# A change to a kernel

A Trainium2 kernel in raw Bass. Each change is traced through the code before it is run; then its result is given, and at the end why.

## The inputs

From the reference program:

~~~python
kernel_name = 'mk_adj_resnorm_d4_adj_r2_6dda3e'
~~~

The reference program's inputs, by name, type and shape:

~~~text
x: float32 [8, 1024, 128]
adj: int32 [8, 1024, 1024]
L0_gnn_W_a: float32 [128, 128]
L0_gnn_bias: float32 [1, 128]
L1_gnn_W: float32 [128, 128]
L1_gnn_b: float32 [128]
L1_gnn_a: float32 [64, 1]
L2_gnn_W: float32 [128, 128]
L2_gnn_a: float32 [256, 1]
L3_gnn_W: float32 [128, 128]
L3_gnn_a: float32 [256, 1]
~~~

## The kernel

This version passes the check below. Parts that the changes do not touch are left out, as marked.

~~~python
import concourse.bass as bass
from concourse import mybir
from concourse.alu_op_type import AluOpType as ALU
from contextlib import ExitStack
F32 = mybir.dt.float32
BF16 = mybir.dt.bfloat16
I32 = mybir.dt.int32
ACT = mybir.ActivationFunctionType
AX = mybir.AxisListType
MAXIMUM = bass.bass_isa.ReduceOp.max
class Signal:
    def __init__(self, semaphore, per_round):
        self.sem, self.per_round = semaphore, per_round
    def at(self, rnd, k):
        return self.sem, rnd * self.per_round + k + 1
def graph_attention_stack(nc, x_in, adj_in, w0_in, bias0_in, w1_in, b1_in, a1_in, w2_in, a2_in, w3_in, a3_in, out):
    B, N, F = x_in.shape
    P = 128
    NT = N // P
    HALF = 512
    SLOTS = 2
    ROUNDS = B // SLOTS
# ... lines 23 to 25 left out
    MASKED = -float(2 ** 53)
    HEADS = {1: 4, 2: 1, 3: 1}
    DH = {l: F // HEADS[l] for l in HEADS}
    W = {0: w0_in, 1: w1_in, 2: w2_in, 3: w3_in}
    UNITS = [(1, s, h) for s in range(SLOTS) for h in range(HEADS[1])] + [(l, s, 0) for l in (2, 3) for s in range(SLOTS)]
    NU = len(UNITS)
    PREPS = [(l, s) for l in (1, 2, 3) for s in range(SLOTS)]
    NU1 = SLOTS * HEADS[1]
# ... lines 34 to 38 left out
    C1 = DH[1] + 1
    PARTS = 3
    BLOCKS_PER_BANK = 3
    x_v = x_in.rearrange("b (t p) f -> b p t f", p=P)
    out_v = out.rearrange("b (t p) f -> b p t f", p=P)
    adj_v = adj_in.rearrange("b (t p) m -> b t p m", p=P)
    ctx = ExitStack()
    with ctx:
        def sb(name, shape, dt=F32):
            return ctx.enter_context(nc.sbuf_tensor(name, shape, dt))
# ... lines 49 to 61 left out
        minus_half = sb("minus_half", [P, NT])
# ... lines 63 to 68 left out
        v1 = [sb(f"v1_{s}", [P, NT, PARTS, HEADS[1], 2 * C1], BF16) for s in range(SLOTS)]
        v = [v1[s][:, :, :, :, :].rearrange("p t a k c -> p (t a k c)")[:, 0:NT * 2 * (F + 1)].bitcast(F32).rearrange("p (t c) -> p t c", t=NT)
             for s in range(SLOTS)]
        v_rest = [sb(f"v_rest{i}", [P, NT, HEADS[1], C1]) for i in range(2)]
# ... lines 73 to 78 left out
        tmp = [sb(f"tmp{s}", [P, NT, F]) for s in range(SLOTS)]
# ... lines 80 to 87 left out
        top = sb("top", [P, NL0])
# ... lines 89 to 94 left out
        h_mean = [sb(f"h_mean{s}", [P, F]) for s in range(SLOTS)]
# ... lines 96 to 101 left out
        e_w = [sb(f"e_w{s}", [P, NT, 4]) for s in range(SLOTS)]
        d_w = [sb(f"d_w{s}", [P, NT, 4]) for s in range(SLOTS)]
        den = [sb(f"den{i}", [P, NT]) for i in range(2)]
# ... lines 105 to 110 stand in the diff
        scores_ps = [banks(0, 2), banks(2, 2)]
        probT_ps = banks(4, 2)
        av_ps = ps[:, 6, 0:F]
        maskT_ps = ps[:, 7, :].bitcast(BF16)
        prep_ps = {p: banks(0, 2) if p == (1, 0) else banks(6, 2) for p in PREPS}
        PREP_BANKS = {(1, 0): (2, 3, 7), (1, 1): (6, 7, 4), (2, 0): (6, 7, 4), (2, 1): (2, 3, 5), (3, 0): (0, 1, 4), (3, 1): (2, 3, 5)}
        UNIT_BANKS = {u: (0, 1) if u % 2 == 0 else (2, 3) for u in range(NU1)}
        UNIT_BANKS |= {u: (0, 1, 4) if u % 2 == 0 else (2, 3, 5) for u in range(NU1, NU)}
        PER_BANK = {1: 4, 2: 3, 3: 3}
        COLS = {1: 2 * C1, 2: F + 1, 3: F + 1}
        LINK_BANKS = (4, 5)
        LINK_GROUPS = [(0, 3, 4), (3, 3, 5), (6, 2, 4)]
        def unit_block(u, it):
            l = UNITS[u][0]
            b, i = divmod(it, PER_BANK[l])
            return ps[:, UNIT_BANKS[u][b], i * COLS[l]:(i + 1) * COLS[l]]
# ... lines 127 to 134 left out
        def bank_groups(u):
            l = UNITS[u][0]
            for b, first in enumerate(range(0, NT, PER_BANK[l])):
                n = min(PER_BANK[l], NT - first)
                yield first, n, ps[:, UNIT_BANKS[u][b], 0:n * COLS[l]].rearrange("p (t c) -> p t c", c=COLS[l])
# ... lines 140 to 142 left out
        def signal(name, per_round):
            primed.append(Signal(sem(name), per_round))
            return primed[-1]
        weights_in, zeroed, iota_done = sem("weights_in"), sem("zeroed"), sem("iota_done")
# ... lines 147 to 153 stand in the diff
        xT_done = signal("xT_done", SLOTS + len(PREPS))
        xT_made = signal("xT_made", SLOTS + len(PREPS))
        xw_done = signal("xw_done", SLOTS)
# ... lines 157 to 165 left out
        h_done = signal("h_done", len(PREPS))
        h_made = signal("h_made", 2 * SLOTS)
        mean_made = signal("mean_made", len(PREPS))
# ... lines 169 to 174 left out
        rows_done = signal("rows_done", len(PREPS))
        rows_read = signal("rows_read", len(PREPS))
        g_wide_made = signal("g_wide_made", NU1)
        g_spread = signal("g_spread", len(PREPS) - SLOTS)
        signs_made = signal("signs_made", NU1 * NT)
        compared_made = signal("compared_made", NU1 * NT)
        compared_used = signal("compared_used", NU1 * NT)
        links_done = signal("links_done", 2 * SLOTS)
        links_made = signal("links_made", 2 * SLOTS)
        product_made = signal("product_made", 2 * SLOTS)
        high_made = signal("high_made", 2 * SLOTS)
        rest_made = signal("rest_made", 2 * SLOTS)
        middle_made = signal("middle_made", 2 * SLOTS)
        v1_made = signal("v1_made", 2 * SLOTS)
# ... lines 189 to 194 stand in the diff
        x_raised = signal("x_raised", 3 * SLOTS)
        z_exp = signal("z_exp", 3 * SLOTS)
# ... lines 197 to 224 stand in the diff
                  + prepare(2, 1)[:3] + tiles("weights", 8, 3, 6) + tiles("weigh", 8, 3, 6) + prepare(2, 1)[3:]
                  + tiles("weights", 8, 6, 8) + tiles("weigh", 8, 6, 8)
                  + tiles("weights", 9, 0, 8) + tiles("weigh", 9, 0, 8)
                  + [("read", 8), ("exp_z", 2, 0), ("residual", 2, 0), ("norm", 2, 0)] + prepare(3, 0)
                  + [("read", 9), ("exp_z", 2, 1), ("residual", 2, 1)] + tiles("weights", 10, 0, 2) + tiles("weigh", 10, 0, 2)
                  + [("norm", 2, 1)] + prepare(3, 1)[:3] + tiles("weights", 10, 2, 5) + tiles("weigh", 10, 2, 5) + prepare(3, 1)[3:]
                  + tiles("weights", 10, 5, 8) + tiles("weigh", 10, 5, 8)
# ... lines 232 to 238 stand in the diff
                sp.sem_inc(s.sem, 1)
            for l in W:
                sp.dma_start(w[l][:, 0:F], W[l]).then_inc(weights_in, 16)
            sp.dma_start(bias0[:, :], bias0_in.broadcast_to([P, F])).then_inc(weights_in, 16)
            sp.dma_start(b1[:, :], b1_in.rearrange("(a f) -> a f", a=1).broadcast_to([P, F])).then_inc(weights_in, 16)
            sp.dma_start(b1_col[:, :], b1_in.rearrange("(f a) -> f a", a=1)).then_inc(weights_in, 16)
            sp.wait_ge(zeroed, 1)
            D1 = DH[1]
            for k in range(HEADS[1]):
                rows = slice(k * D1, (k + 1) * D1)
                sp.dma_start(a_row[1][rows, k * D1:k * D1 + 1], a1_in[0:D1, :]).then_inc(weights_in, 16)
                sp.dma_start(a_col[1][rows, k:k + 1], a1_in[D1:2 * D1, :]).then_inc(weights_in, 16)
            sp.dma_start(a_col[2][:, :], a2_in[0:F, :]).then_inc(weights_in, 16)
            sp.dma_start(a_row[2][:, :], a2_in[F:2 * F, :]).then_inc(weights_in, 16)
# ... lines 253 to 268 stand in the diff
            T = nc.tensor
            pe.wait_ge(weights_in, 16 * WEIGHT_DMAS)
            pe.wait_ge(iota_done, 3)
# ... lines 272 to 287 left out
            with pe.Fori(0, ROUNDS) as rnd:
                def scores(n):
                    s, it = divmod(n, NT)
# ... lines 291 to 325 left out
                def prep_transpose(l, s):
                    i = PREPS.index((l, s))
                    pe.wait_ge(*x_made.at(rnd, 2 * (l - 1) + s + 1))
# ... lines 329 to 338 left out
                def prep_features(l, s):
# ... lines 340 to 346 left out
                    else:
                        pe.wait_ge(*unit_read.at(rnd, (None, None, None, NU1, NU1 + 1, NU1 + 2)[i]))
                    for first, n, dst in prep_groups(l, s):
                        for k in range(n):
                            last = T.matmul(dst[:, k, :], xT[s][:, (first + k) * P:(first + k + 1) * P], w[l][:, :], start=True, stop=True)
                    pe.wait_ge(*x_sum_made.at(rnd, i + 1))
                    T.matmul(mean_block(l, s), x_sum_wide[s][:, :], w[l][:, 0:F], start=True, stop=True).then_inc(h_done.sem, 1)
                def prep_rows(l, s):
                    i = PREPS.index((l, s))
# ... lines 356 to 358 left out
                        pe.wait_ge(*(h_made if l == 1 else v_made).at(rnd, 2 if l == 1 else 1))
                        if l == 2:
                            pe.wait_ge(*h_made.at(rnd, 3))
# ... lines 362 to 374 stand in the diff
                                for part in range(PARTS):
# ... lines 376 to 383 stand in the diff
                        pe.wait_ge(*unit_read.at(rnd, u - 1))
                    elif u == 1:
                        pe.wait_ge(*top_made.at(rnd, NL0))
                    for jt in range(NT):
                        q = u * NT + jt
                        pe.wait_ge(*compared_made.at(rnd, q + 1))
                        for it in range(NT):
                            for part in range(PARTS):
                                first = jt == 0 and part == 0 and it % PER_BANK[1] == 0
                                last = T.matmul(unit_block(u, it), compared[:, q % CRING, it * P:(it + 1) * P], v1[s][:, jt, part, k, :],
                                                start=first, stop=(jt == NT - 1 and part == PARTS - 1), skip_group_check=True)
                        last.then_inc(compared_used.sem, 1)
                        for f, a in after.get(jt, []):
                            f(*a)
                def weigh(u, jt):
                    l, s, k = UNITS[u]
                    if jt == 0:
                        pe.wait_ge(*v_made.at(rnd, u - NU1 + 1))
                        if l == 2:
                            pe.wait_ge(*h_made.at(rnd, SLOTS + s + 1))
                        pe.wait_ge(*mean_made.at(rnd, PREPS.index((l, s)) + 1))
                        if u == NU1:
                            pe.wait_ge(*unit_read.at(rnd, NU1 - 1))
# ... lines 407 to 409 left out
                    for it in range(NT):
                        first = jt == 0 and it % PER_BANK[l] == 0
# ... lines 412 to 414 left out
                for s in range(SLOTS):
                    pe.wait_ge(*x_in_done[s].at(rnd, 16))
                    if s == 0:
                        pe.wait_ge(*unit_read.at(rnd, 0))
# ... lines 419 to 424 left out
                for n in range(NL0 + 3):
# ... lines 426 to 428 left out
                    if 2 <= n < NL0 + 2:
                        transpose_probs(n - 2)
                    if n >= 3:
# ... lines 432 to 447 stand in the diff
                        steps[name](*args)
        @block.vector
        def _(dve):
            V = nc.vector
# ... lines 452 to 455 left out
            V.memset(minus_half[:, :], -0.5).then_inc(zeroed, 1)
            dve.wait_ge(weights_in, 16 * WEIGHT_DMAS)
            dve.wait_ge(zeroed, 1)
            V.tensor_scalar(b1_wide, ones[:, :], b1_col[:, 0:1], None, ALU.mult).then_inc(setup_dve, 1)
# ... lines 460 to 469 left out
            with dve.Fori(0, ROUNDS) as rnd:
                steps = [0]
                def chained(instruction):
                    steps[0] += 1
                    instruction.then_inc(dve_step.sem, 1)
                    dve.wait_ge(*dve_step.at(rnd, steps[0]))
                def make_mask(n):
# ... lines 477 to 480 left out
                    V.tensor_scalar(mask[:, n % MRING, :], raw[:, n % 2, :], 0.0, MASKED, ALU.is_le, ALU.mult).then_inc(mask_made.sem, 1)
                def row_top(n):
# ... lines 483 to 487 left out
                    V.tensor_scalar(neg_top[:, n:n + 1], top[:, n:n + 1], -1.0, None, ALU.mult).then_inc(top_made.sem, 1)
                def normalise0(n):
# ... lines 490 to 492 left out
                    V.scalar_tensor_tensor(out=z[n // NT][:, n % NT, :], in0=av_ps, scalar=inv_total[:, n:n + 1], in1=bias0[:, :],
                                           op0=ALU.mult, op1=ALU.add).then_inc(z0_made.sem, 1)
                def residual(l, s):
# ... lines 496 to 498 left out
                    else:
                        dve.wait_ge(*x_raised.at(rnd, SLOTS * (l - 1) + s + 1))
                    if l > 1:
                        dve.wait_ge(*unit_read.at(rnd, UNITS.index((l, s, 0)) + 1))
# ... lines 503 to 505 left out
                    else:
                        chained(V.scalar_tensor_tensor(out=x[s][:, :, :], in0=z[s][:, :, :], scalar=0.0, in1=x[s][:, :, :], op0=ALU.max, op1=ALU.add))
                        dve.wait_ge(*z_exp.at(rnd, EXP_INDEX[l, s] + 1))
                        if l == 0:
                            chained(V.tensor_scalar(tmp[s][:, :, :], tmp[s][:, :, :], 1.0, -1.0, ALU.min, ALU.add))
                            chained(V.tensor_tensor(x[s][:, :, :], tmp[s][:, :, :], x[s][:, :, :], ALU.add))
                        else:
                            chained(V.scalar_tensor_tensor(out=x[s][:, :, :], in0=tmp[s][:, :, :], scalar=1.0, in1=x[s][:, :, :], op0=ALU.min, op1=ALU.add))
                    for it in range(NT):
                        last = V.bn_stats(stats[s][:, it, :], x[s][:, it, :])
                    chained(last)
                    dve.sem_inc(dve_passed, 1)
                    for it in range(NT):
# ... lines 519 to 524 stand in the diff
                    last.then_inc(x_made.sem, 1)
                def terms(l, s):
                    i, H = PREPS.index((l, s)), HEADS[l]
                    dve.wait_ge(*h_done.at(rnd, i + 1))
                    for first, n, src in prep_groups(l, s):
                        if l == 1:
                            last = V.tensor_tensor(t[s][:, first:first + n, :], src[:, :, F:F + 2 * H], b1_t[:, :].rearrange("p (a h) -> p a h", a=1).broadcast_to([P, n, 2 * H]), ALU.add)
                        else:
                            last = V.tensor_copy(t[s][:, first:first + n, 0:1], src[:, :, F:F + 1])
                    chained(last)
                    V.tensor_reduce(t_top[s][:, 0:H], t[s][:, :, 0:H].rearrange("p t h -> p h t"), AX.X, ALU.max).then_inc(t_made.sem, 1)
                    if l == 1:
                        for first, n, src in prep_groups(l, s):
                            last = V.tensor_tensor(h[s][:, first:first + n, :], src[:, :, 0:F], b1[:, :].rearrange("p (a f) -> p a f", a=1).broadcast_to([P, n, F]), ALU.add)
                        last.then_inc(h_made.sem, 1)
                        dve.wait_ge(*h_made.at(rnd, s + 1))
                def mean(l, s):
                    i = PREPS.index((l, s))
                    dve.wait_ge(*h_done.at(rnd, i + 1))
                    if l == 1:
                        made = V.scalar_tensor_tensor(out=h_mean[s][:, :], in0=mean_block(l, s), scalar=1.0 / N, in1=b1[:, :], op0=ALU.mult, op1=ALU.add)
# ... lines 546 to 551 stand in the diff
                    wide_max = t_max[s][:, 0:H].rearrange("p (a h) -> p a h", a=1).broadcast_to([P, NT, H])
                    if l == 1:
                        chained(V.tensor_tensor(t_off[s][:, :, H:2 * H], t[s][:, :, H:2 * H], wide_max, ALU.add))
                        V.tensor_scalar(t_off[s][:, :, H:2 * H], t_off[s][:, :, H:2 * H], 0.0, None, ALU.max)
                    V.tensor_tensor(t_off[s][:, :, 0:H], t[s][:, :, 0:H], wide_max, ALU.subtract).then_inc(t_off_made.sem, 1)
                def values(l, s):
                    i = PREPS.index((l, s))
                    dve.wait_ge(*ed_made.at(rnd, i + 1))
                    if l == 1:
                        h4 = h[s][:, :, :].rearrange("p t (k d) -> p t k d", k=HEADS[1])
                        for i, weight in enumerate((ed_w[s], d_w[s])):
                            if s == 1:
                                dve.wait_ge(*v1_made.at(rnd, i + 1))
                            V.tensor_copy(v_rest[i][:, :, :, DH[1]:C1], weight[:, :, :].rearrange("p t (k a) -> p t k a", a=1))
                            V.tensor_tensor(v_rest[i][:, :, :, 0:DH[1]], h4,
                                            weight[:, :, :].rearrange("p t (k a) -> p t k a", a=1).broadcast_to([P, NT, HEADS[1], DH[1]]),
                                            ALU.mult).then_inc(product_made.sem, 1)
                        return
                    for first, n, src in prep_groups(l, s):
                        V.tensor_tensor(v[s][:, first:first + n, 0:F], src[:, :, 0:F], d_w[s][:, first:first + n, 0:1].broadcast_to([P, n, F]), ALU.mult)
                    V.tensor_copy(v[s][:, :, F:F + 1], d_w[s][:, :, 0:1]).then_inc(v_made.sem, 1)
                def read1(u):
# ... lines 574 to 583 left out
                    last.then_inc(unit_read.sem, 1)
                    dve.wait_ge(*unit_read.at(rnd, u + 1))
                    chained(V.scalar_tensor_tensor(out=den[0][:, :], in0=empty[s][:, :], scalar=float(N), in1=merged[:, :, DH[1]], op0=ALU.mult, op1=ALU.add))
                    chained(V.reciprocal(den[0][:, :], den[0][:, :]))
                    z_part = V.tensor_tensor(z[s][:, :, k * DH[1]:(k + 1) * DH[1]], merged[:, :, 0:DH[1]],
                                             den[0][:, :].rearrange("p (t a) -> p t a", a=1).broadcast_to([P, NT, DH[1]]), ALU.mult)
                    if k == HEADS[1] - 1:
                        z_part.then_inc(z1_made.sem, 1)
                def read(u):
                    l, s, k = UNITS[u]
                    if l == 1:
                        return read1(u)
                    dve.wait_ge(*weights_used.at(rnd, (u - NU1 + 1) * NT))
                    sums = den[u % 2]
                    for first, n, src in bank_groups(u):
# ... lines 599 to 610 stand in the diff
                        dve.wait_ge(*g_spread.at(rnd, u - NU1 + 1))
                        dve.wait_ge(*ed_made.at(rnd, PREPS.index((l, s)) + 1))
                    q = (u - NU1) * NT + jt
                    if q >= RING:
                        dve.wait_ge(*weights_used.at(rnd, q - RING + 1))
                    elif q >= RING - CRING // 2:
                        dve.wait_ge(*compared_used.at(rnd, NU1 * NT))
                    elif q < SRING // 2:
# ... lines 619 to 625 stand in the diff
                    if n + 1 < NL0:
                        make_mask(n + 1)
                    if n < NL0:
# ... lines 629 to 631 left out
                    for name, *args in L0_TAIL.get(n, []):
                        if name in TAIL_STEPS:
                            TAIL_STEPS[name](*args)
                for u in range(NU1):
                    l, s, k = UNITS[u]
# ... lines 637 to 656 left out
        def _(act):
            S = nc.scalar
            with act.Fori(0, ROUNDS) as rnd:
                def copy_xT(i, s, src):
                    act.wait_ge(*xT_done.at(rnd, i + 1))
                    if i < SLOTS:
                        act.wait_ge(*weights_used.at(rnd, 0))
                        S.activation(xT[s][:, :], src, ACT.Copy).then_inc(xT_made.sem, 1)
                    else:
                        S.activation(xT[s][:, :], src, ACT.Copy, accum_out=x_sum[s][:, 0:1]).then_inc(xT_made.sem, 1)
                        act.wait_ge(*xT_made.at(rnd, i + 1))
                        S.activation(x_sum_wide[s][:, :], ones[:, :], ACT.Copy, scale=x_sum[s][:, 0:1]).then_inc(x_sum_made.sem, 1)
                def copy_adjT(n):
                    act.wait_ge(*maskT_done.at(rnd, n + 1))
                    s, it = divmod(n, NT)
                    S.activation(adjT[s][:, :, it * P:(it + 1) * P], maskT_ps.rearrange("p (t i) -> p t i", t=NT), ACT.Copy,
                                 bias=1.0, scale=-1.0 / MASKED).then_inc(adjT_made.sem, 1)
                def positive(n):
# ... lines 675 to 677 left out
                    S.activation(pos[n % 2], scores_ps[n % 2], ACT.Relu, scale=1.0 / SLOPE0 - 1.0).then_inc(pos_made.sem, 1)
                def exponential(n):
# ... lines 680 to 682 left out
                    S.activation(prob[n % 2], pos[n % 2], ACT.Exp, bias=neg_top[:, n:n + 1], accum_out=total[:, n:n + 1]).then_inc(prob_made.sem, 1)
                def copy_probT(n):
                    act.wait_ge(*probT_done.at(rnd, n + 1))
# ... lines 686 to 696 stand in the diff
                def offsets(l, s):
                    act.wait_ge(*t_off_made.at(rnd, PREPS.index((l, s)) + 1))
                    H = HEADS[l]
                    if l == 1:
                        S.activation(ed_w[s][:, :, 0:H], t_off[s][:, :, 0:H], ACT.Exp)
                    else:
                        S.activation(e_w[s][:, :, 0:H], t_off[s][:, :, 0:H], ACT.Exp, scale=1.0 - SLOPE)
# ... lines 704 to 715 stand in the diff
                        for first, n, src in prep_groups(l, s):
                            last = S.activation(h[s][:, first:first + n, :], src[:, :, 0:F], ACT.Copy, bias=-1.0)
                        last.then_inc(h_made.sem, 1)
                def spread(l, s):
                    i = PREPS.index((l, s))
                    act.wait_ge(*rows_done.at(rnd, i + 1))
                    if l == 1:
                        act.wait_ge(*g_wide_made.at(rnd, HEADS[1] * s))
                        S.activation(g_rows[:, :], prep_ps[l, s], ACT.Identity, bias=b1_s[:, 0:1]).then_inc(rows_read.sem, 1)
                    else:
                        u = UNITS.index((l, s, 0))
                        act.wait_ge(*t_max_made.at(rnd, i + 1))
                        if u - GRING < NU1:
                            act.wait_ge(*signs_made.at(rnd, (u - GRING + 1) * NT))
                        else:
                            act.wait_ge(*weights_made.at(rnd, (u - GRING - NU1 + 1) * NT))
                        S.activation(g_wide[:, u % GRING, :], prep_ps[l, s], ACT.Relu, bias=t_max[s][:, 0:1]).then_inc(rows_read.sem, 1)
                        act.wait_ge(*rows_read.at(rnd, i + 1))
                        S.activation(g_wide[:, u % GRING, :], g_wide[:, u % GRING, :], ACT.Exp, scale=-(1.0 - SLOPE)).then_inc(g_spread.sem, 1)
                def sign(u, jt):
# ... lines 736 to 744 left out
                    S.activation(signs[:, q % SRING, :], g_wide[:, u % GRING, :], ACT.Sign, bias=t[s][:, jt, k:k + 1]).then_inc(signs_made.sem, 1)
                def copy_links(s, half):
                    act.wait_ge(*links_done.at(rnd, 2 * s + half + 1))
                    if s == 1 and half == 0:
                        act.wait_ge(*unit_read.at(rnd, HEADS[1]))
# ... lines 750 to 756 stand in the diff
                    act.wait_ge(*xw_done.at(rnd, s + 1))
                    S.activation(h[s][:, :, :], banks(4 + 2 * s, 2).rearrange("p (t f) -> p t f", f=F), ACT.Copy, scale=SLOPE0).then_inc(xw_made.sem, 1)
                for n in range(NL0 + 3):
# ... lines 760 to 767 left out
                    for name, *args in L0_TAIL.get(n, []):
                        if name in TAIL_STEPS:
                            TAIL_STEPS[name](*args)
# ... lines 771 to 778 stand in the diff
                for name, *args in FINISH:
                    if name in TAIL_STEPS:
                        TAIL_STEPS[name](*args)
        @block.gpsimd
        def _(pool):
            G = nc.gpsimd
            G.memset(ident[:, :], 0.0)
            G.memset(identb[:, :], 0.0).then_inc(iota_done, 1)
            pool.wait_ge(iota_done, 1)
            G.affine_select(out=ident[:, :], in_=ident[:, :], compare_op=ALU.not_equal, fill=1.0, base=0, pattern=[[-1, P]],
                            channel_multiplier=1).then_inc(iota_done, 1)
            G.affine_select(out=identb[:, :], in_=identb[:, :], compare_op=ALU.not_equal, fill=1.0, base=0, pattern=[[-1, P]],
                            channel_multiplier=1).then_inc(iota_done, 1)
            with pool.Fori(0, ROUNDS) as rnd:
                steps = [0]
                def chained(instruction):
                    steps[0] += 1
                    instruction.then_inc(pool_step.sem, 1)
                    pool.wait_ge(*pool_step.at(rnd, steps[0]))
                def top(l, s):
                    pool.wait_ge(*t_made.at(rnd, PREPS.index((l, s)) + 1))
                    pool.sem_inc(pool_passed, 1)
                    H = HEADS[l]
                    G.partition_all_reduce(t_max[s][:, 0:H], t_top[s][:, 0:H], P, MAXIMUM).then_inc(t_max_made.sem, 1)
                    pool.wait_ge(*t_max_made.at(rnd, PREPS.index((l, s)) + 1))
                    pool.sem_inc(pool_passed, 1)
                def wide(u):
                    l, s, k = UNITS[u]
                    pool.wait_ge(*g_wide_made.at(rnd, u))
                    pool.wait_ge(*rows_read.at(rnd, PREPS.index((l, s)) + 1))
                    if u >= GRING:
                        pool.wait_ge(*signs_made.at(rnd, (u - GRING + 1) * NT))
                    pool.sem_inc(pool_passed, 1)
                    G.partition_broadcast(g_wide[:, u % GRING, :], g_rows[k * DH[1]:k * DH[1] + 1, :]).then_inc(g_wide_made.sem, 1)
                    pool.wait_ge(*g_wide_made.at(rnd, u + 1))
# ... lines 814 to 829 stand in the diff
                    pool.sem_inc(pool_passed, 1)
                def residual(l, s):
# ... lines 832 to 853 stand in the diff
                            TAIL_STEPS[name](*args)
                for u in range(NU1):
                    for jt in sorted(TAIL[u]):
                        for name, *args in TAIL[u][jt]:
                            if name in TAIL_STEPS:
                                TAIL_STEPS[name](*args)
                for name, *args in FINISH:
                    if name in TAIL_STEPS:
                        TAIL_STEPS[name](*args)
                assert steps[0] == POOL_STEPS, steps[0]
# ... lines 864 to 880 left out
~~~

## The check

Each version is built for the chip and then run in the instruction-level simulator with its race detector on. The run must end, and the outputs must be finite and agree with the reference within bounds. A version can fail by a data race, a semaphore race, a deadlock, NaN or inf, wrong values, a read of memory that it has not written, or a refusal by the build. The simulator fills memory that was never written with NaN and refuses most reads of bytes that still belong to an earlier tile.

## Change 1, to the kernel above

~~~diff
--- before.py
+++ after.py
@@ -105,6 +105,8 @@
         stats = [sb(f"stats{s}", [P, NT, 6]) for s in range(SLOTS)]
         mean_var = [sb(f"mean_var{s}", [P, NT, 2]) for s in range(SLOTS)]
         rstd = [sb(f"rstd{s}", [P, NT]) for s in range(SLOTS)]
+        shift = [sb(f"shift{s}", [P, NT]) for s in range(SLOTS)]
+        mean_exp = [sb(f"mean_exp{s}", [P, F]) for s in range(SLOTS)]
         ps = ctx.enter_context(nc.psum_tensor("ps", [P, 8, HALF], F32))
         def banks(a, n):
             return ps[:, a:a + n, :].rearrange("p b c -> p (b c)")
@@ -147,7 +149,7 @@
         setup_pe, setup_dve = sem("setup_pe"), sem("setup_dve")
         x_in_done = [signal(f"x_in_done{s}", 16) for s in range(SLOTS)]
         adj_in_done = [signal(f"adj_in_done{i}", 16 * NL0 // 2) for i in range(2)]
-        out_done = signal("out_done", 16 * SLOTS)
+        out_done = [signal(f"out_done{s}", 16) for s in range(SLOTS)]
         mask_made = signal("mask_made", NL0)
         maskT_done = signal("maskT_done", NL0)
         adjT_made = signal("adjT_made", NL0)
@@ -189,6 +191,9 @@
         g_nat_made = signal("g_nat_made", SLOTS)
         weights_made = signal("weights_made", (NU - NU1) * NT)
         weights_used = signal("weights_used", (NU - NU1) * NT)
+        inv_made = signal("inv_made", NU - NU1)
+        mean_exp_made = signal("mean_exp_made", NU - NU1)
+        mean_elu_made = signal("mean_elu_made", NU - NU1)
         unit_read = signal("unit_read", NU)
         z1_made = signal("z1_made", SLOTS)
         filled = signal("filled", 3 * SLOTS)
@@ -197,28 +202,31 @@
         var_made = signal("var_made", 4 * SLOTS)
         rstd_made = signal("rstd_made", 4 * SLOTS)
         x_made = signal("x_made", 4 * SLOTS)
-        ACT_STEPS, POOL_STEPS, DVE_STEPS = 0, 4 * SLOTS, 106
+        ACT_STEPS, POOL_STEPS, DVE_STEPS = 0, 4 * SLOTS + 2 * 3 * SLOTS, 106
         dve_step, pool_step = signal("dve_step", DVE_STEPS), signal("pool_step", POOL_STEPS)
         EXP_INDEX = {(0, 0): 0, (0, 1): 1, (2, 0): 2, (2, 1): 3, (3, 0): 4, (3, 1): 5}
         dve_passed, pool_passed = sem("dve_passed"), sem("pool_passed")
         block = ctx.enter_context(nc.Block())
         TAIL = {
-            0: {0: [("wide", 1)], 1: [("exp_z", 0, 1), ("residual", 0, 1)], 4: [("norm", 0, 1)]},
-            1: {0: [("wide", 2)], 1: [("read", 0)], 3: [("transpose", 1, 1), ("terms", 1, 1), ("top", 1, 1)], 5: [("offsets", 1, 1), ("values", 1, 1), ("parts", 1, 1), ("mean", 1, 1), ("fill", 1, 1)]},
-            2: {0: [("wide", 3)], 1: [("read", 1), ("spread", 1, 1)]},
-            3: {0: [("wide", 4)], 1: [("read", 2)]},
-            4: {0: [("wide", 5)], 1: [("read", 3)], 3: [("residual", 1, 0)], 5: [("norm", 1, 0)]},
-            5: {0: [("wide", 6)], 1: [("read", 4)]},
-            6: {0: [("wide", 7)], 1: [("read", 5)], 3: [("transpose", 2, 0), ("terms", 2, 0), ("top", 2, 0)],
-                5: [("offsets", 2, 0), ("values", 2, 0), ("mean", 2, 0), ("fill", 2, 0)]},
-            7: {1: [("read", 6), ("parts", 2, 0), ("spread", 2, 0)]},
+            0: {0: [("wide", 1)], 1: [("middle", 1, 0), ("lowest", 1, 0), ("fill", 1, 0)], 3: [("exp_z", 0, 1), ("residual", 0, 1)],
+                6: [("norm", 0, 1)], 7: [("links", 0, 0)]},
+            1: {0: [("wide", 2)], 2: [("links", 0, 1)], 4: [("read", 0)], 5: [("transpose", 1, 1)], 7: [("terms", 1, 1), ("top", 1, 1)]},
+            2: {0: [("wide", 3)], 1: [("offsets", 1, 1), ("values", 1, 1), ("mean", 1, 1), ("high", 1, 1), ("rest", 1, 1)], 3: [("read", 1)],
+                6: [("middle", 1, 1), ("lowest", 1, 1)]},
+            3: {0: [("spread", 1, 1), ("wide", 4)], 1: [("fill", 1, 1)], 3: [("read", 2)]},
+            4: {0: [("wide", 5)], 3: [("read", 3), ("residual", 1, 0)], 6: [("norm", 1, 0), ("links", 1, 0)]},
+            5: {0: [("wide", 6)], 2: [("links", 1, 1)], 4: [("read", 4), ("transpose", 2, 0)]},
+            6: {0: [("wide", 7)], 3: [("read", 5), ("terms", 2, 0), ("top", 2, 0)],
+                5: [("offsets", 2, 0), ("values", 2, 0), ("mean", 2, 0)]},
+            7: {0: [("parts", 2, 0), ("mean_exp", 2, 0), ("mean_elu", 2, 0), ("fill", 2, 0)], 2: [("spread", 2, 0)], 3: [("read", 6)]},
         }
         L0_TAIL = {11: [("exp_z", 0, 0)], 12: [("residual", 0, 0)], 13: [("norm", 0, 0)],
                    16: [("transpose", 1, 0), ("terms", 1, 0), ("top", 1, 0)],
-                   17: [("offsets", 1, 0), ("values", 1, 0), ("parts", 1, 0), ("mean", 1, 0), ("fill", 1, 0)], 18: [("spread", 1, 0), ("wide", 0)]}
+                   17: [("spread", 1, 0), ("wide", 0), ("offsets", 1, 0), ("values", 1, 0), ("mean", 1, 0)], 18: [("high", 1, 0), ("rest", 1, 0)]}
         def prepare(l, s):
             return [("transpose", l, s), ("features", l, s), ("rows", l, s), ("terms", l, s), ("top", l, s), ("offsets", l, s),
-                    ("spread", l, s), ("values", l, s), ("mean", l, s), ("parts", l, s), ("fill", l, s)]
+                    ("spread", l, s), ("values", l, s), ("mean", l, s), ("parts", l, s), ("mean_exp", l, s),
+                    ("mean_elu", l, s), ("fill", l, s)]
         def tiles(name, u, first, end):
             return [(name, u, jt) for jt in range(first, end)]
         FINISH = ([("read", 7), ("residual", 1, 1)] + tiles("weights", 8, 0, 3) + tiles("weigh", 8, 0, 3) + [("norm", 1, 1)]
@@ -232,7 +240,6 @@
                   + tiles("weights", 11, 0, 8) + tiles("weigh", 11, 0, 8)
                   + [("read", 10), ("exp_z", 3, 0), ("residual", 3, 0), ("norm", 3, 0)]
                   + [("read", 11), ("exp_z", 3, 1), ("residual", 3, 1), ("norm", 3, 1)])
-        LINK_AT = (6, 7)
         @block.sync
         def _(sp):
             for s in primed:
@@ -253,16 +260,18 @@
             sp.dma_start(a_row[3][:, :], a3_in[0:F, :]).then_inc(weights_in, 16)
             sp.dma_start(a_col[3][:, :], a3_in[F:2 * F, :]).then_inc(weights_in, 16)
             with sp.Fori(0, ROUNDS) as rnd:
-                for s in range(SLOTS):
-                    sp.wait_ge(*out_done.at(rnd, 0))
-                    sp.dma_start(x[s][:, :, :], x_v[rnd * SLOTS + s, :, :, :]).then_inc(x_in_done[s].sem, 16)
                 for n in range(NL0):
                     sp.wait_ge(*mask_made.at(rnd, max(0, n - 1)))
                     sp.dma_start(raw[:, n % 2, :], adj_v[rnd * SLOTS + n // NT, n % NT, :, :]).then_inc(adj_in_done[n % 2].sem, 16)
+                    if n == 1:
+                        for s in range(SLOTS):
+                            sp.wait_ge(*out_done[s].at(rnd, 0))
+                            sp.dma_start(x[s][:, :, :], x_v[rnd * SLOTS + s, :, :, :]).then_inc(x_in_done[s].sem, 16)
                 for s in range(SLOTS):
                     sp.wait_ge(*x_made.at(rnd, 6 + s + 1))
-                    sp.dma_start(out_v[rnd * SLOTS + s, :, :, :], x[s][:, :, :]).then_inc(out_done.sem, 16)
-            sp.wait_ge(*out_done.at(0, ROUNDS * out_done.per_round))
+                    sp.dma_start(out_v[rnd * SLOTS + s, :, :, :], x[s][:, :, :]).then_inc(out_done[s].sem, 16)
+            for s in range(SLOTS):
+                sp.wait_ge(*out_done[s].at(0, ROUNDS * out_done[s].per_round))
         WEIGHT_DMAS = 7 + 2 * HEADS[1] + 4
         @block.tensor
         def _(pe):
@@ -362,13 +371,13 @@
                     for c in range(N // HALF):
                         last = T.matmul(prep_ps[l, s][:, c * HALF:(c + 1) * HALF], w_row[l][:, :], xT[s][:, c * HALF:(c + 1) * HALF], start=True, stop=True)
                     last.then_inc(rows_done.sem, 1)
-                def link(s):
+                def link(s, half):
                     pe.wait_ge(*v1_made.at(rnd, 2 * s + 2))
                     pe.wait_ge(*adjT_made.at(rnd, (s + 1) * NT))
                     if s == 0:
                         pe.wait_ge(*probT_made.at(rnd, NL0))
-                    for first, n, bank in LINK_GROUPS:
-                        if first == 6:
+                    for first, n, bank in (LINK_GROUPS[2:] if half else LINK_GROUPS[:2]):
+                        if half:
                             pe.wait_ge(*links_made.at(rnd, 2 * s + 1))
                         for i in range(n):
                             for jt in range(NT):
@@ -376,8 +385,7 @@
                                     last = T.matmul(ps[:, bank, i * HEADS[1] * C1:(i + 1) * HEADS[1] * C1],
                                                     adjT[s][:, jt, (first + i) * P:(first + i + 1) * P], v1[s][:, jt, part, :, C1:2 * C1],
                                                     start=(jt == 0 and part == 0), stop=(jt == NT - 1 and part == PARTS - 1))
-                        if first > 0:
-                            last.then_inc(links_done.sem, 1)
+                    last.then_inc(links_done.sem, 1)
                 def unit1(u, after):
                     l, s, k = UNITS[u]
                     if u >= 2:
@@ -432,16 +440,14 @@
                         weigh_x(n - 3)
                     for step in {15: [prep_transpose], 16: [prep_features, prep_rows]}.get(n, []):
                         step(1, 0)
-                link(0)
-                unit1(0, {7: [(prep_transpose, (1, 1))]})
-                unit1(1, {2: [(prep_features, (1, 1))], 6: [(prep_rows, (1, 1))]})
-                unit1(2, {})
+                unit1(0, {2: [(link, (0, 0))], 5: [(link, (0, 1))], 7: [(prep_transpose, (1, 1))]})
+                unit1(1, {4: [(prep_features, (1, 1))]})
+                unit1(2, {2: [(prep_rows, (1, 1))]})
                 unit1(3, {})
-                link(1)
-                unit1(4, {})
-                unit1(5, {7: [(prep_transpose, (2, 0))]})
-                unit1(6, {2: [(prep_features, (2, 0))], 6: [(prep_rows, (2, 0))]})
-                unit1(7, {})
+                unit1(4, {2: [(link, (1, 0))], 7: [(link, (1, 1))]})
+                unit1(5, {2: [(prep_transpose, (2, 0))]})
+                unit1(6, {1: [(prep_features, (2, 0))]})
+                unit1(7, {0: [(prep_rows, (2, 0))]})
                 steps = {"weigh": weigh, "transpose": prep_transpose, "features": prep_features, "rows": prep_rows}
                 for name, *args in FINISH:
                     if name in steps:
@@ -519,6 +525,8 @@
                         last = V.bn_aggr(mean_var[s][:, it, :], stats[s][:, it, :])
                     last.then_inc(var_made.sem, 1)
                 def norm(l, s):
+                    if l >= 2:
+                        return
                     dve.wait_ge(*rstd_made.at(rnd, 2 * l + s + 1))
                     for it in range(NT):
                         last = V.tensor_scalar(x[s][:, it, :], x[s][:, it, :], mean_var[s][:, it, 0:1], rstd[s][:, it:it + 1], ALU.subtract, ALU.mult)
@@ -546,6 +554,12 @@
                     else:
                         made = V.tensor_scalar(h_mean[s][:, :], mean_block(l, s), 1.0 / N, None, ALU.mult)
                     made.then_inc(mean_made.sem, 1)
+                def mean_elu(l, s):
+                    u = UNITS.index((l, s, 0)) - NU1
+                    dve.wait_ge(*mean_exp_made.at(rnd, u + 1))
+                    chained(V.tensor_scalar(mean_exp[s][:, :], mean_exp[s][:, :], 1.0, -1.0, ALU.min, ALU.add))
+                    V.scalar_tensor_tensor(out=h_mean[s][:, :], in0=h_mean[s][:, :], scalar=0.0, in1=mean_exp[s][:, :],
+                                           op0=ALU.max, op1=ALU.add).then_inc(mean_elu_made.sem, 1)
                 def offsets(l, s):
                     i, H = PREPS.index((l, s)), HEADS[l]
                     dve.wait_ge(*t_max_made.at(rnd, i + 1))
@@ -599,12 +613,19 @@
                         last = V.scalar_tensor_tensor(out=sums[:, first:first + n], in0=empty[s][:, first:first + n], scalar=float(N),
                                                       in1=src[:, :, F], op0=ALU.mult, op1=ALU.add)
                     chained(last)
-                    chained(V.reciprocal(sums[:, :], sums[:, :]))
-                    dve.wait_ge(*filled.at(rnd, PREPS.index((l, s)) + 1))
-                    for it in range(NT):
-                        last = V.scalar_tensor_tensor(out=z[s][:, it, :], in0=unit_block(u, it)[:, 0:F], scalar=sums[:, it:it + 1], in1=tmp[s][:, it, :],
-                                                      op0=ALU.mult, op1=ALU.add)
-                    last.then_inc(unit_read.sem, 1)
+                    V.reciprocal(sums[:, :], sums[:, :]).then_inc(inv_made.sem, 1)
+                def rest(l, s):
+                    if s == 0:
+                        for i in range(2):
+                            dve.wait_ge(*high_made.at(rnd, i + 1))
+                            V.tensor_tensor(v_rest[i][:, :, :, :], v_rest[i][:, :, :, :], v1[s][:, :, 0, :, i * C1:(i + 1) * C1],
+                                            ALU.subtract).then_inc(rest_made.sem, 1)
+                def lowest(l, s):
+                    if s == 0:
+                        for i in range(2):
+                            dve.wait_ge(*middle_made.at(rnd, i + 1))
+                            V.tensor_tensor(v1[s][:, :, 2, :, i * C1:(i + 1) * C1], v_rest[i][:, :, :, :], v1[s][:, :, 1, :, i * C1:(i + 1) * C1],
+                                            ALU.subtract).then_inc(v1_made.sem, 1)
                 def weights(u, jt):
                     l, s, k = UNITS[u]
                     if jt == 0:
@@ -619,7 +640,7 @@
                         dve.wait_ge(*compared_made.at(rnd, NU1 * NT))
                     V.scalar_tensor_tensor(out=ring[:, (q + CRING // 2) % RING, :], in0=g_wide[:, u % GRING, :], scalar=e_w[s][:, jt, 0:1],
                                            in1=adjT[s][:, jt, :], op0=ALU.max, op1=ALU.mult).then_inc(weights_made.sem, 1)
-                TAIL_STEPS = {"residual": residual, "norm": norm, "terms": terms, "mean": mean,
+                TAIL_STEPS = {"residual": residual, "norm": norm, "terms": terms, "mean": mean, "mean_elu": mean_elu, "rest": rest, "lowest": lowest,
                               "offsets": offsets, "values": values, "read": read, "weights": weights}
                 make_mask(0)
                 for n in range(NL0 + 3):
@@ -686,11 +707,29 @@
                     if n >= 2:
                         act.wait_ge(*av_done.at(rnd, n - 1))
                     S.activation(probT[n % 2], probT_ps, ACT.Copy).then_inc(probT_made.sem, 1)
+                def read(u):
+                    l, s, k = UNITS[u]
+                    if l > 1:
+                        act.wait_ge(*inv_made.at(rnd, u - NU1 + 1))
+                        for it in range(NT):
+                            last = S.activation(z[s][:, it, :], unit_block(u, it)[:, 0:F], ACT.Copy, scale=den[u % 2][:, it:it + 1])
+                        last.then_inc(unit_read.sem, 1)
+                def norm(l, s):
+                    if l > 1:
+                        act.wait_ge(*rstd_made.at(rnd, SLOTS * l + s + 1))
+                        for it in range(NT):
+                            last = S.activation(x[s][:, it, :], x[s][:, it, :], ACT.Identity, scale=rstd[s][:, it:it + 1], bias=shift[s][:, it:it + 1])
+                        last.then_inc(x_made.sem, 1)
+                def mean_exponential(l, s):
+                    act.wait_ge(*mean_made.at(rnd, PREPS.index((l, s)) + 1))
+                    S.activation(mean_exp[s][:, :], h_mean[s][:, :], ACT.Exp).then_inc(mean_exp_made.sem, 1)
                 def exp_z(l, s):
                     if l == 0:
                         act.wait_ge(*z0_made.at(rnd, (s + 1) * NT))
                     else:
                         act.wait_ge(*unit_read.at(rnd, UNITS.index((l, s, 0)) + 1))
+                        act.wait_ge(*filled.at(rnd, PREPS.index((l, s)) + 1))
+                        act.wait_ge(*x_raised.at(rnd, PREPS.index((l, s)) + 1))
                     S.activation(tmp[s][:, :, :], z[s][:, :, :], ACT.Exp).then_inc(z_exp.sem, 1)
                 def transposed(l, s):
                     copy_xT(SLOTS + PREPS.index((l, s)), s, prep_ps[l, s])
@@ -704,12 +743,16 @@
                     S.activation(d_w[s][:, :, 0:H], t_off[s][:, :, 0:H], ACT.Exp, scale=SLOPE).then_inc(ed_made.sem, 1)
                     if l == 1:
                         S.activation(g_nat[s][:, :, 0:H], t_off[s][:, :, H:2 * H], ACT.Exp, scale=-(1.0 - SLOPE)).then_inc(g_nat_made.sem, 1)
+                def part(l, s, k):
+                    made, waited = ((high_made, product_made), (middle_made, rest_made))[k]
+                    for i in range(2):
+                        act.wait_ge(*waited.at(rnd, 2 * s + i + 1))
+                        S.activation(v1[s][:, :, k, :, i * C1:(i + 1) * C1], v_rest[i][:, :, :, :], ACT.Copy).then_inc(made.sem, 1)
+                def high(l, s):
+                    part(l, s, 0)
+                def middle(l, s):
+                    part(l, s, 1)
                 def parts(l, s):
-                    if l == 1:
-                        for made, waited, part in ((high_made, product_made, 0), (middle_made, rest_made, 1)):
-                            for i in range(2):
-                                act.wait_ge(*waited.at(rnd, 2 * s + i + 1))
-                                S.activation(v1[s][:, :, part, :, i * C1:(i + 1) * C1], v_rest[i][:, :, :, :], ACT.Copy).then_inc(made.sem, 1)
                     if l == 2:
                         act.wait_ge(*v_made.at(rnd, s + 1))
                         act.wait_ge(*mean_made.at(rnd, SLOTS + s + 1))
@@ -750,7 +793,8 @@
                     for first, n, bank in (LINK_GROUPS[2:] if half else LINK_GROUPS[:2]):
                         last = S.activation(linked[:, first:first + n, :], ps[:, bank, 0:n * HEADS[1] * C1].rearrange("p (t c) -> p t c", t=n), ACT.Copy)
                     last.then_inc(links_made.sem, 1)
-                TAIL_STEPS = {"exp_z": exp_z, "transpose": transposed, "offsets": offsets, "parts": parts, "spread": spread}
+                TAIL_STEPS = {"exp_z": exp_z, "transpose": transposed, "offsets": offsets, "parts": parts, "spread": spread,
+                              "links": copy_links, "high": high, "middle": middle, "read": read, "norm": norm, "mean_exp": mean_exponential}
                 for s in range(SLOTS):
                     copy_xT(s, s, scores_ps[s])
                 for s in range(SLOTS):
@@ -771,8 +815,6 @@
                 for u in range(NU1):
                     for jt in range(NT):
                         sign(u, jt)
-                        if UNITS[u][2] == 0 and jt in (LINK_AT[0], LINK_AT[1]):
-                            copy_links(UNITS[u][1], LINK_AT.index(jt))
                         for name, *args in TAIL[u].get(jt, []):
                             if name in TAIL_STEPS:
                                 TAIL_STEPS[name](*args)
@@ -814,16 +856,20 @@
                     pool.sem_inc(pool_passed, 1)
                 def fill(l, s):
                     i = PREPS.index((l, s))
-                    pool.wait_ge(*mean_made.at(rnd, i + 1))
+                    if l == 1:
+                        pool.wait_ge(*mean_made.at(rnd, i + 1))
+                    else:
+                        pool.wait_ge(*mean_elu_made.at(rnd, i - SLOTS + 1))
                     G.tensor_tensor(tmp[s][:, :, :], h_mean[s][:, :].rearrange("p (a f) -> p a f", a=1).broadcast_to([P, NT, F]),
                                     empty[s][:, :].rearrange("p (t a) -> p t a", a=1).broadcast_to([P, NT, F]), ALU.mult).then_inc(filled.sem, 1)
                     pool.wait_ge(*filled.at(rnd, i + 1))
-                    if l == 1:
-                        raised = G.tensor_tensor(x[s][:, :, :], x[s][:, :, :], tmp[s][:, :, :], ALU.add)
-                    elif l == 2:
+                    raised = G.tensor_tensor(x[s][:, :, :], x[s][:, :, :], tmp[s][:, :, :], ALU.add)
+                    if l > 1:
+                        chained(raised)
+                    if l == 2:
                         pool.wait_ge(*h_made.at(rnd, SLOTS + s + 1))
                         raised = G.tensor_tensor(x[s][:, :, :], x[s][:, :, :], h[s][:, :, :], ALU.add)
-                    else:
+                    elif l == 3:
                         raised = G.tensor_tensor(x[s][:, :, :], x[s][:, :, :], ones[:, :].rearrange("p (a f) -> p a f", a=1).broadcast_to([P, NT, F]), ALU.subtract)
                     raised.then_inc(x_raised.sem, 1)
                     pool.wait_ge(*x_raised.at(rnd, i + 1))
@@ -832,22 +878,29 @@
                     pool.wait_ge(*var_made.at(rnd, 2 * l + s + 1))
                     pool.sem_inc(pool_passed, 1)
                     chained(G.tensor_scalar(rstd[s][:, :], mean_var[s][:, :, 1], EPS, None, ALU.add))
-                    G.tensor_tensor(rstd[s][:, :], rstd[s][:, :], minus_half[:, :], ALU.pow).then_inc(rstd_made.sem, 1)
+                    made = G.tensor_tensor(rstd[s][:, :], rstd[s][:, :], minus_half[:, :], ALU.pow)
+                    if l > 1:
+                        chained(made)
+                        chained(G.tensor_tensor(shift[s][:, :], mean_var[s][:, :, 0], rstd[s][:, :], ALU.mult))
+                        made = G.tensor_scalar(shift[s][:, :], shift[s][:, :], -1.0, None, ALU.mult)
+                    made.then_inc(rstd_made.sem, 1)
                     pool.wait_ge(*rstd_made.at(rnd, 2 * l + s + 1))
                     pool.sem_inc(pool_passed, 1)
-                def values(l, s):
-                    if l == 1:
+                def rest(l, s):
+                    if s == 1:
                         for i in range(2):
                             pool.wait_ge(*high_made.at(rnd, 2 * s + i + 1))
                             G.tensor_tensor(v_rest[i][:, :, :, :], v_rest[i][:, :, :, :], v1[s][:, :, 0, :, i * C1:(i + 1) * C1],
                                             ALU.subtract).then_inc(rest_made.sem, 1)
+                def lowest(l, s):
+                    if s == 1:
                         for i in range(2):
                             pool.wait_ge(*middle_made.at(rnd, 2 * s + i + 1))
                             G.tensor_tensor(v1[s][:, :, 2, :, i * C1:(i + 1) * C1], v_rest[i][:, :, :, :], v1[s][:, :, 1, :, i * C1:(i + 1) * C1],
                                             ALU.subtract).then_inc(v1_made.sem, 1)
                         pool.wait_ge(*v1_made.at(rnd, 2 * s + 2))
                         pool.sem_inc(pool_passed, 1)
-                TAIL_STEPS = {"top": top, "values": values, "wide": wide, "fill": fill, "residual": residual}
+                TAIL_STEPS = {"top": top, "rest": rest, "lowest": lowest, "wide": wide, "fill": fill, "residual": residual}
                 for n in range(NL0 + 3):
                     for name, *args in L0_TAIL.get(n, []):
                         if name in TAIL_STEPS:
~~~

### Trace

1. Hunks in order.
 - Buffers: `shift[s]` [P,8] and `mean_exp[s]` [P,F] are new.
 - `out_done` becomes one signal per slot. New signals: `inv_made`, `mean_exp_made`, `mean_elu_made`, 4 per round each.
 - `POOL_STEPS` goes from 8 to 20; `DVE_STEPS` stays 106.
 - `TAIL`, `L0_TAIL` and `prepare` are rescheduled, and `LINK_AT` is dropped.
 - SP: the x loads move after the adjacency load n=1, and the final waits are per slot.
 - PE: `link(s, half)` is split over banks 4,5 and then 4. The calls move from in front of `unit1(0)` and `unit1(4)` to inside them.
 - DVE: `norm` returns for l>=2; `mean_elu`, `rest`, `lowest` are added; `read` ends at the reciprocal.
 - ACT: `read`, `norm`, `mean_exponential`, `high`, `middle` and extra waits in `exp_z` are added; the v1 part is removed from `parts`.
 - Pool: `fill` adds into x for every layer; `residual` makes `shift`; `rest` and `lowest` act for s=1 only.

2. Do the step counts hold? Pool: `residual` runs 8 times with one chained step, giving 8. For l>1 (4 calls) two more are chained, giving 8 more. `fill` for l>1 chains once, 4 calls. The total is 20 = 8 + 12, so the assert holds. DVE: `read` loses `chained(V.reciprocal(...))` in 4 units, and `mean_elu` gains one in 4 calls. The net is 0 and 106 stands.

3. Does the fill arithmetic survive? An empty row previously had z = mean, then elu. Now z = 0 for it and x receives `tmp = elu(mean) * empty`. `mean_elu` computes min(exp(m),1)-1 + max(m,0), which is elu(m). For l=2 the -1 comes from `h` with `bias=-1.0`; for l=3 it comes from subtracting `ones`. The values agree.

4. Is `tmp[s]` overwritten by `exp_z` while Pool still reads it? `act.wait_ge(*x_raised.at(rnd, PREPS.index((l, s)) + 1))` orders that. For (2,0) it waits for 3, which is the third fill in Pool's order (1,0),(1,1),(2,0). It closes there.

5. ACT `norm` computes x*rstd + shift, with shift = -mean*rstd. The [P,1] scale and bias are legal ScalarE operands. `rstd_made.at(rnd, SLOTS*l+s+1)` equals Pool's 2*l+s+1, and the increment now sits on the last `shift` instruction, behind chained steps. `x_made` is incremented once, because DVE returns early for l>=2.

6. ACT `read` takes `den[u % 2]` after `inv_made` = u-NU1+1. The next write of the same `den`, for u+2, follows other waits on `unit_read` through residual. For u=8, DVE residual(2,0) waits `unit_read` 9 before read(10). That is ordered.

7. PE link banks. `link(0,0)` writes banks 4 and 5. `link(0,1)` waits `links_made` 1 and rewrites bank 4. `link(1,0)` writes bank 4, last read by ACT `copy_links(0,1)` at TAIL[1][2]. The wait on `v1_made` 4 follows ACT's `middle(1,1)` at TAIL[2][6], later on ACT's queue, which the Trainium skill's PSUM page describes as strict FIFO. No conflict shows.

8. Removed order around `link`. In the old code `link(0)` ran before `unit1(0, ...)`, and its first line was `pe.wait_ge(*v1_made.at(rnd, 2 * s + 2))`. It therefore also guarded every read of `v1[0]` in units 0 to 3. Now the call is `unit1(0, {2: [(link, (0, 0))], ...})`. The `after` entries run once the matmuls of jt have been issued, so that wait comes after jt = 0, 1 and 2.

9. Does `unit1` hold its own wait? Its full body is printed: `if u >= 2: unit_read`, `elif u == 1: top_made`, then per jt `pe.wait_ge(*compared_made.at(rnd, q + 1))`. For u=0 the first two do not apply. At jt=0 PE waits only for `compared_made` 1 and then issues matmuls whose moving operand is `v1[s][:, jt, part, k, :]` for part 0, 1 and 2.

10. Who writes those bytes for s=0?
 - Part 0: ACT `high(1,0)` in L0_TAIL[18], before the sign loop.
 - Part 1: ACT `middle(1,0)`, now TAIL[0][1]. The ACT loop prints `sign(u, jt)` and then the tail steps, so part 1 comes after sign(0,1).
 - Part 2: DVE `lowest(1,0)`, TAIL[0][1], after `dve.wait_ge(*middle_made.at(rnd, i + 1))`, incrementing `v1_made` to 1 and 2.

11. Could `compared_made` 1 imply them? It needs signs of q=0. `sign(0,0)` is issued on ACT before sign(0,1), hence before `middle(1,0)`. The DVE comparison lines are left out. For the first comparison to follow part 2, they would have to hold it until the tail keyed to jt=1 had run; no printed line does so. On the printed lines PE can pass `compared_made` 1 after sign(0,0) and one comparison, while part 1 and part 2 of tile jt=0 are still unwritten. The write and read touch the same bytes: [128, 2*C1] bf16 columns of k=0, parts 1 and 2.

12. What does the run show there? In round 0 those bytes of `v1[0]` were not written before. In later rounds they hold the aliased `v[0]` of layers 2 and 3. ACT's and DVE's writes and PE's read of tile jt=0 have no semaphore between them. This is an unordered write/read pair in every round. Stale or unwritten contents would follow if PE wins, but the missing order is what a race detector sees either way.

13. Unit 4 by the same question. `unit1(4)` waits `unit_read` 3 and `compared_made` 33. Pool `lowest(1,1)` at TAIL[2][6] waits `v1_made` 4 before it proceeds to `wide(4)` at TAIL[3][0]. That broadcast feeds sign(4,0), which feeds the comparison. Slot 1 is therefore ordered transitively, and only slot 0 is exposed.

14. Banks 2 and 3 under `unit1(1)`: prep (1,0) was read there by DVE terms. By then PE has passed `v1_made` 2 inside unit 0, later than those reads. Prep (1,1) writes bank 4 at unit 1 jt=4, after the `xT` copy that ACT does at TAIL[1][5], beyond `copy_links(0,1)`. Both are ordered.

15. SP: the x load waits `out_done[s].at(rnd, 0)`. Loads for n=0,1 need no x, so no cycle arises. The per-slot semaphores leave each wait meeting only its own DMA.

16. Weighing. The counts, arithmetic, aliasing of `tmp` and link banks hold. The one open fault is `unit1(0)` reading `v1[0]` parts 1 and 2 with `v1_made` waited for only after jt=2. It is met early in the first round, on essentially every schedule. A report as a read of unwritten memory or NaN is the nearest alternative, but the forecast is a data race on `v1[0]`.

Verdict before the run: it fails with a data race (chance of passing: 6 in 100).

### Result

The version read memory that it had not written, or went out of bounds.

~~~text
RuntimeError: Attempt to read data for sbuf tensor v1_0 (id: 38) accessed memory that's uninitialized
~~~

## Trying a fix

Steps 8 to 12 found this fault. The message's `v1_0` is `v1[0]`; its uninitialized bytes are parts 1 and 2, which `unit1(0, ...)` reads ahead of `link(0, 0)`'s wait for `v1_made` 2. `unit1` must wait itself; `k == 0` also restores unit 4's direct wait.

~~~diff
--- before.py
+++ after.py
@@ -389,4 +389,6 @@
                 def unit1(u, after):
                     l, s, k = UNITS[u]
+                    if k == 0:
+                        pe.wait_ge(*v1_made.at(rnd, 2 * s + 2))
                     if u >= 2:
                         pe.wait_ge(*unit_read.at(rnd, u - 1))
~~~

All parts of `v1[s]` are now complete before the slot's first matmul reads them. The new risk is a deadlock in unit 0: `lowest` follows the tail of jt = 1, so two comparisons must fit in `compared` before PE releases any, which is likely. For unit 4 the wait follows from `wide(4)`. No step count changes. A second fault in the large reschedule, hidden by the early stop, remains the main risk. Chance of passing: 80 in 100.

The patched version passed the check.

The run confirms that the wait at the head of `unit1` removes the unwritten read and brings no deadlock; the patched version was not run on a chip. It cures the fault. Unit 0 gives up issuing its first tiles before `lowest(1, 0)` has finished. For unit 4 the wait repeats what `wide(4)` already orders. The forecast's room in `compared` rested on left-out comparison lines, as its "likely" says.

## Why change 1 failed

The deciding rule is the check's: memory never written may as a rule not be read by a plain matmul. The simulator fills such memory with NaN.

In the passing kernel `link(0)` stood before `unit1(0, ...)` and `link(1)` before `unit1(4, {})`, so the wait on `v1_made` at the head of `link` also guarded the units.

The Trainium skill's architecture page says that the engines run in parallel and synchronise only through semaphores. A chip could therefore multiply stale bytes, in later rounds the aliased `v[0]`, into the sums (not run).

The trace in hindsight. Steps 8 to 11 found the true cause. Step 12 went wrong in turning it into a forecast: "the missing order is what a race detector sees either way". That assumed that a race report comes before the report of an uninitialised read, without checking it.

Step 12 had itself just recorded that in round 0 "those bytes of `v1[0]` were not written before". PE needs one sign and one comparison. Part 1 needs a further `sign(0, 1)` and then the copies in `middle`, and part 2 needs a DVE subtraction after each copy. The first read therefore very likely meets untouched memory, which the check refuses on its own account.

Step 16 called the fault present "on essentially every schedule", yet kept the read of unwritten memory as only "the nearest alternative"; its own ordering pointed to that one.

The deciding counts of steps 2 and 13 hold. Step 7 was false in one clause: ACT's `copy_links(0,1)` is not the last reader of bank 4 before `link(1,0)`. `PREP_BANKS` gives bank 4 to prep (1,1) as well, as step 14 says, and DVE reads that prep later, in the steps keyed to `TAIL[1][7]` and `TAIL[2][1]`. The conclusion still stands, because `unit1(4)` waits for `unit_read` 3, which DVE raises in `read(2)`, keyed to `TAIL[3][3]`.

The patched version passed with the rest of the reschedule unchanged, so no second fault showed behind the first in this check.

To carry over. When a call that carries a wait is moved later on its engine, list every read and write that the wait also guarded. If the missing order lets the first round's read come well ahead of the bytes' first write, expect the unwritten-memory report rather than a race report.
